# A change to a kernel

A Trainium2 kernel in raw Bass. Each change is traced through the code before it is run; then its result is given, and at the end why.

## The inputs

From the reference program:

~~~python
kernel_name = 'mk_flamingo_gated_d2_seqx_r8_19c38b'
~~~

The reference program's inputs, by name, type and shape:

~~~text
x: float32 [8, 128, 512]
ctx_4096: float32 [8, 128, 512]
mask_1x1xSxS2_ff0: float32 [1, 1, 128, 128]
g_xattn: float32 [2]
g_ffn: float32 [2]
L0_xattn_q_proj_w: float32 [4096, 512]
L0_xattn_k_proj_w: float32 [1024, 512]
L0_xattn_v_proj_w: float32 [1024, 512]
L0_xattn_o_proj_w: float32 [512, 4096]
L0_xattn_q_norm_w: float32 [128]
L0_xattn_k_norm_w: float32 [128]
L0_ffn_up: float32 [16, 32, 128]
L0_ffn_down: float32 [16, 128, 32]
L0_ffn_perm: int32 [512]
L1_xattn_Wt: float32 [128, 128]
L1_xattn_Wp: float32 [128, 128]
L1_xattn_Wg: float32 [128, 128]
L1_xattn_Wz: float32 [128, 16]
L1_xattn_gn_w: float32 [128]
L1_xattn_gn_b: float32 [128]
L1_ffn_gate_w: float32 [8, 512]
L1_ffn_gate_b: float32 [8]
L1_ffn_expert_w: float32 [8, 512, 512]
L1_ffn_expert_b: float32 [8, 512]
~~~

## The kernel

This version passes the check below. Parts that the changes do not touch are left out, as marked.

~~~python
from contextlib import ExitStack
import concourse.bass as bass
from concourse.bass import IndirectOffsetOnAxis
from concourse import mybir
F32 = mybir.dt.float32
F32R = mybir.dt.float32r
I32 = mybir.dt.int32
ALU = mybir.AluOpType
ACT = mybir.ActivationFunctionType
LN_EXP_SET = "natural_log_exp_and_others"
AX_X = mybir.AxisListType.X
P = 128
B = 8
HB = B // 2
D = 512
KT = D // P
T = B * P
HG = 4
G = 8
UNITS = G * B
E = 8
# ... lines 22 to 28 stand in the diff
RSTD, SHIFT, TOKEN = D, D + 1, D + 2
ORDER = (6, 7, 4, 5, 0, 1, 2, 3)
SLOTS = 6
NOWHERE = 1e9
# ... lines 33 to 36 left out
THIRDS = ((0, HB), (HB, HB + 2), (HB + 2, B))
def reached(eng, sem, value):
    if not (isinstance(value, int) and value <= 0):
        eng.wait_ge(sem, value)
def per_block(col, n):
    return col.unsqueeze(2).to_broadcast([P, col.shape[1], n])
def blocks(ap, k=HG):
    return ap.rearrange("p (k n) -> p k n", k=k)
def newton_rsqrt(eng, sem, count, half, seed, tmp, out, three_halves):
    eng.tensor_tensor(tmp, seed, seed, ALU.mult).then_inc(sem, 1)
    eng.wait_ge(sem, count + 1)
    eng.tensor_tensor(tmp, tmp, half, ALU.mult).then_inc(sem, 1)
    eng.wait_ge(sem, count + 2)
    eng.tensor_tensor(tmp, three_halves[:, 0:tmp.shape[1]], tmp, ALU.subtract).then_inc(sem, 1)
    eng.wait_ge(sem, count + 3)
    return eng.tensor_tensor(out, seed, tmp, ALU.mult)
def layernorm_stats(dve, s, b, step, count):
    dve.bn_stats(s.bn[:, b, :], s.x[:, b, :]).then_inc(step, 1)
    dve.wait_ge(step, count + 1)
    return dve.bn_aggr(s.mv[:, b, :], s.bn[:, b, :])
def updates_with_stats(dve, s, update, updated, bn_done, mv_done, xval_done, groups):
    for lo, hi in groups:
        for i in range(lo, hi + 2):
            if i < hi:
                update(i).then_inc(updated, 1)
            if lo + 1 <= i <= hi:
                dve.wait_ge(updated, i)
                dve.bn_stats(s.bn[:, i - 1, :], s.x[:, i - 1, :]).then_inc(bn_done, 1)
            if i >= lo + 2:
                dve.wait_ge(bn_done, i - 1)
                dve.bn_aggr(s.mv[:, i - 2, :], s.bn[:, i - 2, :]).then_inc(mv_done, 1)
        layernorm_var(dve, s, mv_done, hi, slice(lo, hi)).then_inc(xval_done, 1)
def negated_shift(dve, s, cols, rstd, shift):
    return dve.scalar_tensor_tensor(out=shift[:, cols], in0=s.mv[:, cols, 0], scalar=-1.0, in1=rstd[:, cols],
                                    op0=ALU.mult, op1=ALU.mult)
def layernorm_var(dve, s, step, count, cols):
    dve.wait_ge(step, count)
    return dve.tensor_scalar(s.xval[:, cols], s.mv[:, cols, 1], EPS, 0.5, ALU.add, ALU.mult)
# ... lines 75 to 77 left out
    def sb(self, name, shape, dt=F32):
        return self.ctx.enter_context(self.nc.sbuf_tensor(name, shape, dt))
    def sem(self, name):
        self.sems.append(self.nc.alloc_semaphore(name))
        return self.sems[-1]
# ... lines 83 to 85 left out
def project_kv(nc, d, s):
    with ExitStack() as ctx:
# ... lines 88 to 93 left out
        junk = m.sb("kv_junk", [P, D])
# ... lines 95 to 100 left out
        ss = m.sb("k_ss", [P, 2, HG])
        lnss = m.sb("k_lnss", [P, 2, HG])
        seed = m.sb("k_seed", [P, 2, HG])
        val = m.sb("k_val", [P, 2, HG])
        tmp = m.sb("k_tmp", [P, 2, HG])
        rstd = m.sb("k_rstd", [P, 2, HG])
# ... lines 107 to 124 left out
        sumsq_done, ln_done, seed_done = m.sem("k_sumsq"), m.sem("k_ln"), m.sem("k_seeded")
        newton, rstd_done = m.sem("k_newton"), m.sem("k_rstd_done")
# ... lines 127 to 139 left out
        stage = ExitStack()
        block = stage.enter_context(nc.Block())
        @block.sync
        def _(sp):
            for kt in range(KT):
                sp.dma_start(ctx_raw[:, kt, 0:HALF], d.ctxT[:, kt, 0:HALF]).then_inc(first_ld[kt], 16)
                sp.dma_start(w_raw[:, 0, kt, :], d.kv_w[0][:, kt, :]).then_inc(first_ld[kt], 16)
            sp.dma_start(ctx_raw[:, :, HALF:T], d.ctxT[:, :, HALF:T]).then_inc(ctx_ld, 16)
# ... lines 148 to 156 left out
            for i in range(NU):
# ... lines 158 to 163 left out
                if i < NK:
                    sp.wait_ge(kT_copied, i + 1)
                    sp.dma_start(d.kT_scr[4 * w:4 * w + 4, :, b * P:(b + 1) * P].rearrange("g d t -> d g t"),
                                 blocks(kT_st[:, i % 2, :])).then_inc(kT_stored[i % 2], 16)
                else:
                    sp.wait_ge(v_copied, i - NK + 1)
                    sp.dma_start(d.v_scr[4 * (w - 2):4 * (w - 2) + 4, :, b, :].rearrange("g t d -> t g d"),
                                 blocks(v_st[:, i % 2, :])).then_inc(v_stored[i % 2], 16)
                if i == 3 * B + 2:
# ... lines 173 to 177 left out
                    sp.dma_start(s.mask[:, :], d.mask).then_inc(first_ld[2], 16)
# ... lines 179 to 182 left out
        def _(act):
            for kt in range(KT):
                act.wait_ge(first_ld[kt], 32)
                act.activation(ctx_hi[:, kt, 0:HALF], ctx_raw[:, kt, 0:HALF], ACT.Copy).then_inc(ctx_hi_done, 1)
            act.wait_ge(ctx_ld, 16)
            for kt in range(KT):
                act.activation(ctx_hi[:, kt, HALF:T], ctx_raw[:, kt, HALF:T], ACT.Copy).then_inc(ctx_hi_done, 1)
# ... lines 190 to 192 left out
            for i in range(NU):
                if i < NK:
# ... lines 195 to 202 left out
                    last.then_inc(sumsq_done, 1)
                    act.wait_ge(sumsq_done, i + 1)
                    act.activation(lnss[:, i % 2, :], ss[:, i % 2, :], ACT.Ln, bias=s.eps[:, 0:1], scale=1.0 / P)\
                        .then_inc(ln_done, 1)
                    act.wait_ge(ln_done, i + 1)
                    act.activation(seed[:, i % 2, :], lnss[:, i % 2, :], ACT.Exp, scale=-0.5).then_inc(seed_done, 1)
                else:
# ... lines 210 to 213 left out
                    act.activation(v_st[:, i % 2, :], kv_ps[i % 3][:, :], ACT.Copy).then_inc(v_copied, 1)
                if i == NK - 1:
                    act.wait_ge(xval_done, 1)
                    act.activation(xtmp[:, :], xval[:, :], ACT.Ln, scale=2.0).then_inc(xln_ln, 1)
                    act.wait_ge(xln_ln, 1)
                    act.activation(xseed[:, :], xtmp[:, :], ACT.Exp, scale=-0.5).then_inc(xseed_done, 1)
# ... lines 220 to 225 left out
        def _(pool):
            pool.memset(s.c15[:, :], 1.5).then_inc(s.c15_set, 1)
            pool.wait_ge(s.c15_set, 1)
            for i in range(NK):
                pool.wait_ge(sumsq_done, i + 1)
                reached(pool, rstd_done, i)
                pool.tensor_scalar(val[:, i % 2, :], ss[:, i % 2, :], 0.5 / P, 0.5 * EPS, ALU.mult, ALU.add)\
                    .then_inc(newton, 1)
                pool.wait_ge(seed_done, i + 1)
                pool.wait_ge(newton, 4 * i + 1)
                reached(pool, k_scaled, i - 1)
                newton_rsqrt(pool, newton, 4 * i + 1, val[:, i % 2, :], seed[:, i % 2, :], tmp[:, i % 2, :],
                             rstd[:, i % 2, :], s.c15).then_inc(rstd_done, 1)
# ... lines 239 to 242 left out
        def _(dve):
            dve.memset(s.eps[:, :], EPS).then_inc(s.eps_set, 1)
# ... lines 245 to 268 left out
            for i in range(NU):
                w, b = divmod(i, B)
                if i < NK:
                    dve.wait_ge(rstd_done, i + 1)
                    dve.wait_ge(kv_done, i + 1)
                    reached(dve, kT_done, i - 1)
                    dve.tensor_tensor(blocks(k_sb[:, i % 2, :]), blocks(kv_ps[i % 3][:, :]),
                                      per_block(rstd[:, i % 2, :], P), ALU.mult).then_inc(k_scaled, 1)
# ... lines 277 to 292 left out
                if i == HB + B:
                    dve.wait_ge(stats_step, 2 * B)
                    dve.tensor_scalar(xval[:, :], mv[:, :, 1], EPS, 0.5, ALU.add, ALU.mult).then_inc(xval_done, 1)
# ... lines 296 to 308 left out
        def _(pe):
            for i in range(NU):
# ... lines 311 to 316 left out
                tok = slice(b * P, (b + 1) * P)
                for kt in range(KT):
# ... lines 319 to 322 left out
                    hi, lo = w_hi[:, w % 2, kt, :], w_lo[:, w % 2, kt, :]
                    pe.matmul(kv_ps[i % 3][:, :], ctx_hi[:, kt, tok], hi, start=(kt == 0), stop=False)
                    pe.matmul(kv_ps[i % 3][:, :], ctx_lo[:, kt, tok], hi, start=False, stop=False)
                    last = pe.matmul(kv_ps[i % 3][:, :], ctx_hi[:, kt, tok], lo, start=False, stop=(kt == KT - 1))
                last.then_inc(kv_done, 1)
                if 2 <= i < NK + 2:
# ... lines 329 to 333 left out
                    for h in range(HG):
                        last = pe.transpose(kT_ps[n % 2][:, h * P:(h + 1) * P], k_sb[:, n % 2, h * P:(h + 1) * P],
                                            s.ident[:, :])
                    last.then_inc(kT_done, 1)
                if XT0 <= i < XT0 + B:
# ... lines 339 to 341 left out
                    for kt in range(KT):
                        last = pe.transpose(xT_ps[n % 2][:, kt * P:(kt + 1) * P], xln[:, n % 2, kt * P:(kt + 1) * P],
                                            s.ident[:, :])
                    last.then_inc(xT_done, 1)
        stage.close()
        m.clear_sems()
def attention(nc, d, s, block):
    with ExitStack() as ctx:
        m = Mem(nc, ctx)
        wq_raw, wo_raw = s.w_raw[:, 0, :, :], s.w_raw[:, 1, :, :]
        odd_hi, odd_lo = s.at("odd_hi", [P, 2, KT, D], 80, F32R), s.at("odd_lo", [P, 2, KT, D], 96, F32R)
        mv, xln2 = s.mv, s.hid
        wq_hi, wo_hi = [[w[:, i, :, :] for w in (s.w_hi, odd_hi)] for i in range(2)]
        wq_lo, wo_lo = [[w[:, i, :, :] for w in (s.w_lo, odd_lo)] for i in range(2)]
# ... lines 356 to 380 stand in the diff
        v_ld = [m.sem(f"v_ld{i}") for i in range(2)]
        wq_hi_done, wo_hi_done = m.sem("wq_hi_done"), m.sem("wo_hi_done")
        wq_lo_done, wo_lo_done = m.sem("wq_lo_done"), m.sem("wo_lo_done")
        x_step, xval_done = m.sem("x1_step"), s.xval2_done
# ... lines 385 to 395 stand in the diff
        pv_done, oT_hi_done, oT_lo_done = m.sem("pv_done"), m.sem("oT_hi_done"), m.sem("oT_lo_done")
        o_done, acc_done = m.sem("o_done"), m.sem("acc_done")
        s.stage_sems = m.sems
        s.q_done, s.o_done, s.acc_done, s.pT_lo_done, s.oT_lo_done = q_done, o_done, acc_done, pT_lo_done, oT_lo_done
        xT_ps, z_ps = [s.ps[i] for i in (0, 1, 4, 5)], [s.ps[i] for i in (0, 3, 0, 1)]
# ... lines 401 to 410 stand in the diff
            for b in range(2, B):
# ... lines 412 to 426 stand in the diff
                def v_half(c):
                    reached(sp, v_hi_done, 8 * g - 4 + 4 * c)
                    reached(sp, v_lo_done, 8 * g - 4 + 4 * c)
                    sp.dma_start(v_raw[:, 4 * c:4 * c + 4, :], d.v_scr[g, :, 4 * c:4 * c + 4, :])\
                        .then_inc(v_ld[c], 16)
                def kT_half(c):
# ... lines 433 to 456 stand in the diff
                sp.dma_start(dst, src).then_inc(s.gate_ld, 16)
            fill(0)
            sp.wait_ge(s.exp_b_split, 2)
            sp.dma_start(d.exp_b2[0], s.exp_b_hi[:, :].bitcast(F32)).then_inc(s.exp_b_stored, 16)
            sp.dma_start(d.exp_b2[1], s.exp_b_lo[:, :].bitcast(F32)).then_inc(s.exp_b_stored, 16)
            sp.wait_ge(q_done, 8 * G - 8)
            sp.wait_ge(o_done, 8 * G - 8)
            sp.dma_start(s.ctx_nat[:, :, :], d.ctx).then_inc(s.ctx_nat_ld, 16)
        @block.scalar
        def _(act):
            act.wait_ge(qeps_set, 1)
            def oT_split(u, b, g, odd):
                act.wait_ge(pv_done, u + 1)
                reached(act, o_done, u)
                act.activation(oT_hi[:, :], oT_ps[:, :], ACT.Copy).then_inc(oT_hi_done, 1)
            def exps(u, b, g, odd):
                act.wait_ge(max_done, u + 1)
                for h in range(HG):
                    last = act.activation(p_sb[:, b % 2, h * P:(h + 1) * P], p_sb[:, b % 2, h * P:(h + 1) * P],
                                          ACT.Exp, bias=nmax[:, b % 2, h:h + 1],
# ... lines 477 to 485 stand in the diff
                act.activation(pT_hi[:, :], pT_ps[:, :], ACT.Copy).then_inc(pT_hi_done, 1)
            def wq_split(kt):
                def stage(u, b, g, odd):
                    if b or (isinstance(g, int) and g == 0):
                        return
                    act.wait_ge(wq_ld, 16 * g)
                    reached(act, q_done, 8 * g - 8)
                    act.activation(wq_hi[odd][:, kt, :], wq_raw[:, kt, :], ACT.Copy).then_inc(wq_hi_done, 1)
                return stage
            def wo_split(h):
                def stage(u, b, g, odd):
                    if b:
                        return
                    reached(act, wo_ld, 16 * g)
                    reached(act, o_done, 8 * g - 8)
                    act.activation(wo_hi[odd][:, h, :], wo_raw[:, h, :], ACT.Copy).then_inc(wo_hi_done, 1)
                return stage
            def v_split(u, b, g, odd):
# ... lines 504 to 521 stand in the diff
                    act.activation(s.exp_b_hi[:, :], s.exp_b[:, :], ACT.Copy).then_inc(s.exp_b_split, 1)
            def seed_ln2(u, b, g, odd):
                if after(u, b, g, HB - 1):
                    act.wait_ge(xval_done, 1)
                    act.activation(s.xtmp[:, 0:HB], s.xval[:, 0:HB], ACT.Ln, scale=2.0).then_inc(xln_ln, 1)
                    act.wait_ge(xln_ln, 1)
                    act.activation(s.xseed[:, 0:HB], s.xtmp[:, 0:HB], ACT.Exp, scale=-0.5).then_inc(xseed_done, 1)
            def copy_xT(u, b, g, odd):
                if after(u, b, g, HB - 1):
                    act.wait_ge(s.exp_b_stored, 32)
                    for n in (0, 1, 2):
                        act.wait_ge(xT_done, n + 1)
                        act.activation(s.xT2[:, :, n * P:(n + 1) * P], blocks(xT_ps[n][:, :]), ACT.Copy)\
                            .then_inc(xT_copied[1], 1)
            def copy_z(*bs):
                for n in bs:
                    act.wait_ge(s.z_done, n + 1)
                    act.activation(s.z[:, n, :], z_ps[n][:, :], ACT.Copy).then_inc(s.z_copied[1], 1)
            def copy_z01(u, b, g, odd):
                if after(u, b, g, B - 2):
                    copy_z(0, 1)
# ... lines 543 to 551 stand in the diff
                pool.wait_ge(v_hi_done, u + 1)
                pool.tensor_tensor(v_lo[:, b % 4, :], v_raw[:, b, :], v_hi[:, b % 4, :].bitcast(F32), ALU.subtract)\
                    .then_inc(v_lo_done, 1)
            def normalize(u, b, g, odd):
                pool.wait_ge(rsum_done, u + 1)
                pool.tensor_tensor(blocks(p_sb[:, b % 2, :]), blocks(p_sb[:, b % 2, :]),
                                   per_block(rsum[:, b % 2, :], P), ALU.mult).then_inc(p_done, 1)
            def wq_split(kt):
                def stage(u, b, g, odd):
                    if b or (isinstance(g, int) and g == 0):
                        return
                    pool.wait_ge(wq_hi_done, 4 * g - 3 + kt)
                    pool.tensor_tensor(wq_lo[odd][:, kt, :], wq_raw[:, kt, :], wq_hi[odd][:, kt, :].bitcast(F32),
                                       ALU.subtract).then_inc(wq_lo_done, 1)
                return stage
            def wo_split(h):
                def stage(u, b, g, odd):
                    if b:
                        return
                    pool.wait_ge(wo_hi_done, 4 * g + h + 1)
                    pool.tensor_tensor(wo_lo[odd][:, h, :], wo_raw[:, h, :], wo_hi[odd][:, h, :].bitcast(F32),
# ... lines 573 to 584 stand in the diff
            def rstd_ln2(u, b, g, odd):
                if after(u, b, g, HB - 1):
                    pool.wait_ge(xseed_done, 1)
                    newton_rsqrt(pool, xnewton, 0, s.xval[:, 0:HB], s.xseed[:, 0:HB], s.xtmp[:, 0:HB],
                                 s.xrstd[:, 0:HB], s.c15).then_inc(xrstd_done, 1)
                    pool.wait_ge(xrstd_done, 1)
                    pool.wait_ge(q_done, 8 * G - 8)
# ... lines 592 to 599 stand in the diff
            dve.memset(s.ones[:, :], 1.0).then_inc(s.ones_set, 1)
            dve.memset(s.gate_c[:, :, :], 0.0).then_inc(s.ones_set, 1)
            dve.memset(s.zero[:, :], 0.0).then_inc(s.ones_set, 1)
            dve.wait_ge(s.ones_set, 3)
# ... lines 604 to 609 stand in the diff
                dve.wait_ge(oT_hi_done, u + 1)
# ... lines 611 to 633 stand in the diff
                dve.reciprocal(rsum[:, b % 2, :], psum_[:, b % 2, :]).then_inc(rsum_done, 1)
            def pT_split(u, b, g, odd):
                dve.wait_ge(pT_hi_done, u + 1)
                dve.tensor_tensor(pT_lo[:, :], pT_ps[:, :], pT_hi[:, :].bitcast(F32), ALU.subtract)\
                    .then_inc(pT_lo_done, 1)
            def accumulate(u, b, g, odd):
                dve.wait_ge(o_done, u + 1)
                reached(dve, acc_done, u)
                dve.scalar_tensor_tensor(out=s.x[:, b, :], in0=o_ps[b % 2][:, :], scalar=s.tgates[:, 0:1],
                                         in1=s.x[:, b, :], op0=ALU.mult, op1=ALU.add).then_inc(acc_done, 1)
            def x_stats(u, b, g, odd):
                if isinstance(g, int) and g == G - 1:
                    dve.wait_ge(acc_done, u + 1)
                    layernorm_stats(dve, s, b, x_step, 2 * b).then_inc(x_step, 1)
                    if b % HB == HB - 1:
                        layernorm_var(dve, s, x_step, 2 * (b + 1), slice(b + 1 - HB, b + 1)).then_inc(xval_done, 1)
            def split_bias(u, b, g, odd):
                if isinstance(g, int) and g == 0 and b == B - 1:
# ... lines 652 to 654 left out
            def copy_xT(u, b, g, odd):
                if after(u, b, g, HB - 1):
                    dve.wait_ge(s.exp_b_stored, 32)
                    for n in (3,):
                        dve.wait_ge(xT_done, n + 1)
                        dve.tensor_copy(s.xT2[:, :, n * P:(n + 1) * P], blocks(xT_ps[n][:, :])).then_inc(xT_copied[0], 1)
            def normalise_ln2(u, b, g, odd):
                if after(u, b, g, HB - 1):
                    dve.wait_ge(xrstd_done, 1)
                    dve.wait_ge(q_done, 8 * G - 8)
                    dve.wait_ge(o_done, 8 * G - 8)
# ... lines 666 to 701 stand in the diff
                for h in range(HG):
                    last = pe.transpose(pT_ps[:, h * P:(h + 1) * P], p_sb[:, b % 2, h * P:(h + 1) * P],
                                        s.ident[:, :])
                last.then_inc(pT_done, 1)
            def o_proj(u, b, g, odd):
# ... lines 707 to 710 left out
                for h in range(HG):
# ... lines 712 to 716 left out
                    last = pe.matmul(o_ps[b % 2][:, :], oh, wo_lo[odd][:, h, :], start=False, stop=(h == HG - 1))
                last.then_inc(o_done, 1)
            def values(u, b, g, odd):
                pe.wait_ge(pT_lo_done, u + 1)
                pe.wait_ge(v_lo_done, u + 1)
                if isinstance(u, int) and u == 0:
                    pe.wait_ge(mT_copied, 1)
                reached(pe, oT_lo_done, u)
                pe.matmul(oT_ps[:, :], v_hi[:, b % 4, :], pT_hi[:, :], start=True, stop=False)
                pe.matmul(oT_ps[:, :], v_lo[:, b % 4, :], pT_hi[:, :], start=False, stop=False)
                pe.matmul(oT_ps[:, :], v_hi[:, b % 4, :], pT_lo[:, :], start=False, stop=True).then_inc(pv_done, 1)
# ... lines 728 to 735 stand in the diff
                        for kt in range(KT):
                            last = pe.transpose(xT_ps[n][:, kt * P:(kt + 1) * P], xln2[:, n, kt * P:(kt + 1) * P],
                                                s.ident[:, :])
                        last.then_inc(xT_done, 1)
            def z_product(n):
                pe.matmul(z_ps[n][:, :], s.mT[:, :], s.ctx_nat[:, n, :], start=True, stop=True).then_inc(s.z_done, 1)
# ... lines 742 to 748 stand in the diff
            def z2(u, b, g, odd):
                if after(u, b, g, B - 1):
                    pe.wait_ge(xT_copied[1], 1)
                    z_product(2)
            def z3(u, b, g, odd):
                if after(u, b, g, B - 1):
                    pe.wait_ge(xT_copied[1], 2)
# ... lines 756 to 763 stand in the diff
        mv, xval, xseed, xtmp, xrstd = s.mv, s.xval, s.xseed, s.xtmp, s.xrstd
        xshift = m.sb("xshift2", [P, B])
        hid, xln2 = s.hid, s.hid
        xT, yU, xg, yT = s.xT2, s.yU, s.xg, s.yT
# ... lines 768 to 775 left out
        newton, xrstd_done, xshift_done = s.xnewton2, s.xrstd2_done, m.sem("xshift2_done")
# ... lines 777 to 800 left out
        xT_ps, z_ps = [s.ps[i] for i in (0, 1, 4, 5)], {4: s.ps[6], 5: s.ps[7], 6: s.ps[2], 7: s.ps[3]}
        up_ps = [s.pairs[i] for i in (3, 1, 2)]
        yT_ps, g_ps = s.ps[0:2], s.ps[6:8]
        y_ps, p_ps, sm_ps = [s.ps[i] for i in (0, 2, 3)], [s.ps[i] for i in (4, 5, 0, 2)], s.ps[1]
        att_ps = s.ps[6]
        PACKS = 3 * KT
        H1 = slice(HB, B)
        ZA, ZD = (4, 5), (6, 7)
        def pack(k):
            if k < KT:
                return k, slice(0, HALF)
# ... lines 812 to 820 left out
        def _(sp):
            for c in range(2):
                for pair in range(2):
                    if c == 0:
                        sp.wait_ge(xT_copied[1], 2 + pair)
                        reached(sp, xT_copied[0], pair)
                    else:
                        sp.wait_ge(xT_copied[1], 4 + pair)
                        sp.wait_ge(xT_copied[0], 2 + pair)
# ... lines 830 to 842 left out
        def _(act):
            def copy_z(b):
                act.wait_ge(z_done, b + 1)
                act.activation(s.z[:, b, :], z_ps[b][:, :], ACT.Copy).then_inc(z_copied[1], 1)
            copy_z(4)
            act.wait_ge(xval_done, 2)
            act.activation(xtmp[:, H1], xval[:, H1], ACT.Ln, scale=2.0).then_inc(xln_ln, 1)
            act.wait_ge(xln_ln, 2)
            act.activation(xseed[:, H1], xtmp[:, H1], ACT.Exp, scale=-0.5).then_inc(xseed_done, 1)
            def normalise2(b):
                act.activation(xln2[:, b, :], s.x[:, b, :], ACT.Identity, bias=xshift[:, b:b + 1],
                               scale=xrstd[:, b:b + 1]).then_inc(xln_done[2], 1)
            def copy_xT(b):
# ... lines 856 to 858 left out
            def copy_g(b):
                act.wait_ge(g_done, b + 1)
                act.activation(s.g[:, b, :], g_ps[b % 2][:, :], ACT.Copy).then_inc(g_copied, 1)
            def seed3(c):
# ... lines 863 to 865 left out
                act.activation(xln3[:, cols], mv[:, cols, 1], ACT.Ln, bias=s.eps[:, 0:1]).then_inc(xln3_ln, 1)
                act.wait_ge(xln3_ln, c + 1)
                act.activation(xseed[:, cols], xln3[:, cols], ACT.Exp, scale=-0.5).then_inc(xseed3_done, 1)
            def normalise3(c):
                act.wait_ge(xshift3_done, c + 1)
                for b in range(*THIRDS[c]):
                    reached(act, p_done, b - HB + 1)
                    act.activation(xln[:, b % HB, :], s.x[:, b, :], ACT.Identity, bias=xshift[:, b:b + 1],
                                   scale=xrstd[:, b:b + 1]).then_inc(xln3_done, 1)
# ... lines 875 to 881 left out
            for k in range(PACKS):
                toks = pack(k)[1]
# ... lines 884 to 889 left out
            def centre(*bs):
                act.wait_ge(col_step, 3)
                for b in bs:
                    act.activation(s.z[:, b, :], s.z[:, b, :], ACT.Identity, bias=s.nmean[:, b:b + 1]).then_inc(centred, 1)
# ... lines 894 to 908 left out
            act.activation(yln[:, :], yvar[:, :], ACT.Ln, bias=s.eps[:, 0:1]).then_inc(yln_done, 1)
            act.wait_ge(yln_done, 1)
            act.activation(yseed[:, :], yln[:, :], ACT.Exp, scale=-0.5).then_inc(yseed_done, 1)
        @block.gpsimd
        def _(pool):
            def scale_ctx(bs):
                for b in bs:
                    pool.tensor_scalar(ctx_res[:, b, :], s.ctx_nat[:, b, :], s.tgates[:, 1:2], s.tb[:, 0:1],
                                       ALU.mult, ALU.add).then_inc(ctx_scaled, 1)
            def scatter(c, jt):
                lo, hi = THIRDS[c]
                pool.wait_ge(yT_copied, c * KT + jt + 1)
                pool.indirect_dma_start(out=d.yT_scr[c],
                                        out_offset=IndirectOffsetOnAxis(ap=s.perm_col[:, jt:jt + 1], axis=0),
                                        in_=yT[:, jt, lo * P:hi * P], in_offset=None).then_inc(scattered[c], 16)
            def rstd3(c):
# ... lines 925 to 927 left out
                newton_rsqrt(pool, newton3, 3 * c, xval[:, cols], xseed[:, cols], xtmp[:, cols], xrstd[:, cols],
                             s.c15).then_inc(xrstd3_done, 1)
# ... lines 930 to 932 left out
            def add_ctx(*bs):
                for b in bs:
                    pool.wait_ge(ctx_scaled, b + 1)
                    pool.wait_ge(x_done, b + 1)
                    pool.tensor_tensor(ctx_res[:, b, :], s.x[:, b, :], ctx_res[:, b, :], ALU.add).then_inc(res_done, 1)
# ... lines 938 to 965 left out
        def _(dve):
# ... lines 967 to 972 left out
            def copy_xT(b):
                dve.wait_ge(xT_done, b + 1)
                dve.tensor_copy(xT[:, :, b * P:(b + 1) * P], blocks(xT_ps[b % 4][:, :])).then_inc(xT_copied[0], 1)
# ... lines 976 to 994 left out
            for k in range(PACKS):
                jt, toks = pack(k)
# ... lines 997 to 1007 left out
            def product(b):
# ... lines 1009 to 1011 left out
                dve.tensor_tensor_reduce(out=prod[:, b % 2, :], in0=p_ps[b % 4][:, :], in1=s.g[:, b, :],
                                         scale=1.0, scalar=0.0, op0=ALU.mult, op1=ALU.add,
                                         accum_out=row[:, b:b + 1]).then_inc(row_done, 1)
# ... lines 1015 to 1056 left out
        def _(pe):
# ... lines 1058 to 1096 left out
            for k in range(PACKS + 1):
                if k < PACKS:
                    jt, toks = pack(k)
# ... lines 1100 to 1108 left out
                if k:
                    n = k - 1
                    jt, toks = pack(n)
# ... lines 1112 to 1148 left out
def experts(nc, d, s, block):
    with ExitStack() as ctx:
# ... lines 1151 to 1168 left out
        newton, xrstd_done, xshift_done = m.sem("newton4"), m.sem("xrstd4_done"), m.sem("xshift4_done")
# ... lines 1170 to 1187 left out
        def run(stages):
            last = max(-ahead for _, ahead in stages)
            first = max(ahead for _, ahead in stages)
            for i in range(-first, TILES + last):
                for stage, ahead in stages:
                    if 0 <= i + ahead < TILES:
                        stage(i + ahead)
        @block.sync
        def _(sp):
# ... lines 1197 to 1215 left out
        def _(act):
            def seed(c):
# ... lines 1218 to 1249 left out
            def normalise(t):
# ... lines 1251 to 1253 left out
                act.activation(xn[:, t % 2, :], xs[:, slot, 0:D], ACT.Identity, bias=xs[:, slot, SHIFT:SHIFT + 1],
                               scale=xs[:, slot, RSTD:RSTD + 1]).then_inc(xn_done, 1)
# ... lines 1256 to 1264 left out
        def _(pool):
            def rstd(c):
# ... lines 1267 to 1292 left out
        def _(dve):
# ... lines 1294 to 1436 left out
        def _(pe):
# ... lines 1438 to 1533 left out
    d.ident, d.qw, d.kw, d.mask = a["ident"], a["q_norm"], a["k_norm"], a["mask"]
    d.g_xattn, d.g_ffn = a["g_xattn"].to_broadcast([P, 2]), a["g_ffn"].to_broadcast([P, 2])
    d.wq, d.wo = a["wq_l"], a["wo_l"]
# ... lines 1537 to 1559 left out
        s.ps = [s.pairs[i // 2][:, i % 2, :] for i in range(8)]
        m.sb("arena", [P, ARENA // 4])
        arena = nc.sbuf_base - ARENA
        s.at = lambda name, shape, kb, dt=F32: nc.alloc_sbuf_tensor_at(name, shape, dt, offset=arena + 1024 * kb)
        s.x = s.at("x_sb", [P, B, D], 0)
        s.xT_hi, s.xT_lo = s.at("xT_hi", [P, KT, T], 16, F32R), s.at("xT_lo", [P, KT, T], 32, F32R)
# ... lines 1566 to 1574 left out
        s.ident = m.sb("ident_sb", [P, P])
        s.gates, s.tgates = m.sb("gates", [P, 4]), m.sb("tgates", [P, 4])
        s.eps, s.eps_set = m.sb("eps", [P, 1]), m.sem("eps_set")
        s.c15, s.c15_set = m.sb("three_halves", [P, B]), m.sem("three_halves_set")
# ... lines 1579 to 1591 left out
        s.ones, s.steps, s.fold = m.sb("ones", [P, P]), m.sb("steps", [P, EXTRA]), m.sb("fold", [P, E])
# ... lines 1593 to 1597 left out
        s.filled, s.ones_set, s.exp_b_ld = m.sem("filled"), m.sem("ones_set"), m.sem("exp_b_ld")
# ... lines 1599 to 1678 left out
~~~

## The check

Each version is built for the chip and then run in the instruction-level simulator with its race detector on. The run must end, and the outputs must be finite and agree with the reference within bounds. A version can fail by a data race, a semaphore race, a deadlock, NaN or inf, wrong values, a read of memory that it has not written, or a refusal by the build. The simulator fills memory that was never written with NaN and refuses most reads of bytes that still belong to an earlier tile.

## Change 1, to the kernel above

~~~diff
--- before.py
+++ after.py
@@ -22,7 +22,9 @@
 FH = 16
 FD = D // FH
 HALF = 512
+ROWS = 32
 EPS = 1e-5
+QAHEAD = 6
 EXTRA = B - 1
 TILES = E + EXTRA
 ROW = D + 4
@@ -356,25 +358,27 @@
         kT, v_raw, mask = s.kT, s.v_raw, s.mask
         v_hi = m.sb("v_hi", [P, 4, P], F32R)
         v_lo = m.sb("v_lo", [P, 4, P], F32R)
-        junk = m.sb("q_junk", [P, D])
-        q_sb = m.sb("q_sb", [P, 2, D])
-        qT_sb = m.sb("qT_sb", [P, 2, D])
+        sq = s.at("q_sq", [P, HG, HALF], 118)
+        qT_sb = m.sb("qT_sb", [P, 2, HG, HALF])
+        same = m.sb("same_row", [P, ROWS])
+        picked = m.sb("picked", [P, 2 * HB, ROWS])
         p_sb = m.sb("p_sb", [P, 2, D])
         pT_hi = m.sb("pT_hi", [P, D], F32R)
         pT_lo = m.sb("pT_lo", [P, D], F32R)
         oT_hi = m.sb("oT_hi", [P, D], F32R)
         oT_lo = m.sb("oT_lo", [P, D], F32R)
-        ss = m.sb("q_ss", [P, 2, HG])
-        lnss = m.sb("q_lnss", [P, 2, HG])
-        seed = m.sb("q_seed", [P, 2, HG])
-        val = m.sb("q_val", [P, 2, HG])
-        tmp = m.sb("q_tmp", [P, 2, HG])
-        rstd = m.sb("q_rstd", [P, 2, HG])
+        ss = m.sb("q_ss", [P, 2, HG * HB])
+        lnss = m.sb("q_lnss", [P, 2, HG * HB])
+        seed = m.sb("q_seed", [P, 2, HG * HB])
+        val = m.sb("q_val", [P, 2, HG * HB])
+        tmp = m.sb("q_tmp", [P, 2, HG * HB])
+        rstd = m.sb("q_rstd", [P, 2, HG * HB])
         nmax = m.sb("nmax", [P, 2, HG])
         psum_ = m.sb("prob_sum", [P, 2, HG])
         rsum = m.sb("rsum", [P, 2, HG])
         qeps = m.sb("qeps", [P, 1])
-        qeps_set = m.sem("qeps_set")
+        three_halves = m.sb("three_halves_q", [P, HG * HB])
+        qeps_set, three_halves_set = m.sem("qeps_set"), m.sem("three_halves_q_set")
         mT_done, mT_copied = m.sem("mT_done"), s.mT_copied
         wq_ld, wo_ld = m.sem("wq_ld"), m.sem("wo_ld")
         kT_ld = [m.sem(f"kT_ld{i}") for i in range(2)]
@@ -385,11 +389,12 @@
         xln_ln, xseed_done, xnewton, xrstd_done = s.xln2_ln, s.xseed2_done, s.xnewton2, s.xrstd2_done
         xln_done, xT_done, xT_copied = s.xln2_done, s.xT2_done, s.xT2_copied
         v_hi_done, v_lo_done = m.sem("v_hi_done"), m.sem("v_lo_done")
-        q_done, q_scaled = m.sem("q_done"), m.sem("q_scaled")
+        q_done, squared = m.sem("q_done"), m.sem("q_squared")
+        ss_done, same_done, picked_done = m.sem("ss_done"), m.sem("same_row_done"), m.sem("ss_picked")
         sumsq_done, ln_done, seed_done = m.sem("q_sumsq"), m.sem("q_ln"), m.sem("q_seeded")
         newton, rstd_done = m.sem("q_newton"), m.sem("q_rstd_done")
         half_done = m.sem("q_half_done")
-        qT_done, qT_copied = m.sem("qT_done"), m.sem("qT_copied")
+        qT_copied = m.sem("qT_copied")
         s_done, masked, max_done = m.sem("s_done"), m.sem("masked"), m.sem("max_done")
         exp_done, rsum_done, p_done = m.sem("exp_done"), m.sem("rsum_done"), m.sem("p_done")
         pT_done, pT_hi_done, pT_lo_done = m.sem("pT_done"), m.sem("pT_hi_done"), m.sem("pT_lo_done")
@@ -401,10 +406,11 @@
         def after(u, b, g, last):
             return isinstance(g, int) and g == G - 1 and b == last
         q_ps, o_ps = s.ps[0:2], s.ps[2:4]
-        qT_ps, s_ps, pT_ps, oT_ps = s.ps[4], s.ps[5], s.ps[6], s.ps[7]
-        def run(eng, stages):
+        ss_ps, s_ps, pT_ps, oT_ps = s.ps[4], s.ps[5], s.ps[6], s.ps[7]
+        def run(eng, stages, last_stages):
             def step(g, odd, b):
-                for stage, ahead in stages:
+                last = isinstance(g, int) and 8 * g + b >= UNITS - QAHEAD
+                for stage, ahead in last_stages if last else stages:
                     u = 8 * g + b + ahead
                     if not isinstance(u, int) or 0 <= u < UNITS:
                         stage(u, (b + ahead) % B, g + (b + ahead) // B, (odd + (b + ahead) // B) % 2)
@@ -412,15 +418,18 @@
                 step(-1, 1, b)
             for b in range(B):
                 step(0, 0, b)
-            with eng.Fori(0, (G - 2) // 2) as r:
+            with eng.Fori(0, (G - 4) // 2) as r:
                 for b in range(B):
                     step(2 * r + 1, 1, b)
                 for b in range(B):
                     step(2 * r + 2, 0, b)
-            for b in range(B):
-                step(G - 1, 1, b)
+            for g in range(G - 3, G):
+                for b in range(B):
+                    step(g, g % 2, b)
             for b in range(4):
                 step(G, 0, b)
+        def unit_of(b):
+            return b // HB, b % HB, slice(b // HB * HALF, (b // HB + 1) * HALF)
         @block.sync
         def _(sp):
             def loads(g):
@@ -433,24 +442,29 @@
                     reached(sp, s_done, 8 * g - 4 + 4 * c)
                     sp.dma_start(kT[:, c * HALF:(c + 1) * HALF], d.kT_scr[g, :, c * HALF:(c + 1) * HALF])\
                         .then_inc(kT_ld[c], 16)
-                reached(sp, wq_lo_done, 4 * g - 4)
-                sp.dma_start(wq_raw[:, :, :], d.wq[g, :, :, :]).then_inc(wq_ld, 16)
                 reached(sp, wo_lo_done, 4 * g)
                 sp.dma_start(wo_raw[:, :, :], d.wo[g, :, :, :]).then_inc(wo_ld, 16)
-                if isinstance(g, int):
+                if isinstance(g, int) and g == 1:
                     sp.dma_start(s.exp_b[:, :], d.exp_b).then_inc(s.exp_b_ld, 16)
                 v_half(0)
                 kT_half(0)
+                if not (isinstance(g, int) and g == G - 1):
+                    load_wq(g + 1)
                 fill(g)
                 v_half(1)
                 kT_half(1)
+            def load_wq(g):
+                reached(sp, wq_lo_done, 4 * g - 4)
+                sp.dma_start(wq_raw[:, :, :], d.wq[g, :, :, :]).then_inc(wq_ld, 16)
             def fill(e):
                 sp.dma_start(d.sorted_x[e].rearrange("(p k) n -> p (k n)", p=P), d.empty).then_inc(s.filled, 16)
+            load_wq(1)
             for q in range(2):
                 sp.wait_ge(s.v_stored[q], 16 * B)
             loads(1)
-            with sp.Fori(2, G) as g:
+            with sp.Fori(2, G - 1) as g:
                 loads(g)
+            loads(G - 1)
             for dst, src in ((s.gate_w[:, :, :], d.gate_w), (s.gate_b[:, :], d.gate_b), (s.eid[:, :], d.eid),
                              (s.rows_before[:, :], d.rows_before), (s.upto[:, :, :], d.upto), (s.base[:, :], d.base),
                              (s.extra_row[:, :], d.extra_row), (s.token[:, :], d.token), (s.fold[:, :], d.fold)):
@@ -477,9 +491,13 @@
                                           accum_out=psum_[:, b % 2, h:h + 1])
                 last.then_inc(exp_done, 1)
             def qT_copy(u, b, g, odd):
-                act.wait_ge(qT_done, u + 1)
-                reached(act, s_done, u - 1)
-                act.activation(qT_sb[:, b % 2, :], qT_ps[:, :], ACT.Copy).then_inc(qT_copied, 1)
+                c, h, _ = unit_of(b)
+                act.wait_ge(q_done, u + 1)
+                reached(act, s_done, u - h - 4)
+                act.activation(qT_sb[:, c, h, :], q_ps[b % 2][:, :], ACT.Copy).then_inc(qT_copied, 1)
+            def square(u, b, g, odd):
+                reached(act, ss_done, 4 * g + b // 2 - 1)
+                act.activation(sq[:, b % HG, :], q_ps[b % 2][:, :], ACT.Square).then_inc(squared, 1)
             def pT_split(u, b, g, odd):
                 act.wait_ge(pT_done, u + 1)
                 reached(act, pv_done, u)
@@ -504,18 +522,15 @@
                 reached(act, v_ld[b // 4], 16 * g)
                 reached(act, pv_done, u - 3)
                 act.activation(v_hi[:, b % 4, :], v_raw[:, b, :], ACT.Copy).then_inc(v_hi_done, 1)
-            def q_stats(u, b, g, odd):
-                act.wait_ge(q_done, u + 1)
-                reached(act, half_done, u - 1)
-                reached(act, sumsq_done, u)
-                for h in range(HG):
-                    last = act.activation(junk[:, h * P:(h + 1) * P], q_ps[b % 2][:, h * P:(h + 1) * P],
-                                          ACT.Square, accum_out=ss[:, b % 2, h:h + 1])
-                last.then_inc(sumsq_done, 1)
-                act.wait_ge(sumsq_done, u + 1)
-                act.activation(lnss[:, b % 2, :], ss[:, b % 2, :], ACT.Ln, bias=qeps[:, 0:1]).then_inc(ln_done, 1)
-                act.wait_ge(ln_done, u + 1)
-                act.activation(seed[:, b % 2, :], lnss[:, b % 2, :], ACT.Exp, scale=-0.5).then_inc(seed_done, 1)
+            def q_seed(u, b, g, odd):
+                c, h, _ = unit_of(b)
+                if h < HG - 1:
+                    return
+                act.wait_ge(sumsq_done, 4 * g + 2 * c + 2)
+                reached(act, rstd_done, 2 * g + c - 1)
+                act.activation(lnss[:, c, :], ss[:, c, :], ACT.Ln, bias=qeps[:, 0:1]).then_inc(ln_done, 1)
+                act.wait_ge(ln_done, 2 * g + c + 1)
+                act.activation(seed[:, c, :], lnss[:, c, :], ACT.Exp, scale=-0.5).then_inc(seed_done, 1)
             def split_bias(u, b, g, odd):
                 if isinstance(g, int) and g == 0 and b == B - 2:
                     act.wait_ge(s.exp_b_ld, 16)
@@ -543,9 +558,11 @@
             def copy_z23(u, b, g, odd):
                 if after(u, b, g, B - 1):
                     copy_z(2, 3)
-            run(act, [(oT_split, -2), (exps, 0), (copy_z01, 0), (qT_copy, 1), (pT_split, -1), (copy_xT, -4), (copy_z23, -2),
-                      (v_split, 2), (q_stats, 2), (seed_ln2, -3), (split_bias, 0)]
-                + [(wq_split(kt), 7 - kt) for kt in range(KT)] + [(wo_split(h), 4 - h) for h in range(HG)])
+            weights = [(wq_split(kt), 10 - kt) for kt in range(KT)] + [(wo_split(h), 4 - h) for h in range(HG)]
+            run(act, [(oT_split, -2), (qT_copy, 5), (square, 5)] + weights
+                + [(exps, 0), (q_seed, 4), (pT_split, -1), (v_split, 2), (split_bias, 0)],
+                [(oT_split, -2), (qT_copy, 5), (square, 5), (pT_split, -1), (v_split, 2), (exps, 0), (q_seed, 4), (copy_z01, 0),
+                 (copy_xT, -4), (copy_z23, -2), (seed_ln2, -3)])
         @block.gpsimd
         def _(pool):
             def v_split(u, b, g, odd):
@@ -573,12 +590,15 @@
                                        ALU.subtract).then_inc(wo_lo_done, 1)
                 return stage
             def q_rstd(u, b, g, odd):
-                pool.wait_ge(half_done, u + 1)
-                pool.wait_ge(seed_done, u + 1)
-                reached(pool, rstd_done, u)
-                reached(pool, q_scaled, u - 1)
-                newton_rsqrt(pool, newton, 3 * u, val[:, b % 2, :], seed[:, b % 2, :], tmp[:, b % 2, :],
-                             rstd[:, b % 2, :], s.c15).then_inc(rstd_done, 1)
+                c, h, _ = unit_of(b)
+                if h < HG - 1:
+                    return
+                pool.wait_ge(half_done, 2 * g + c + 1)
+                pool.wait_ge(seed_done, 2 * g + c + 1)
+                reached(pool, rstd_done, 2 * g + c)
+                reached(pool, masked, u - 7)
+                newton_rsqrt(pool, newton, 3 * (2 * g + c), val[:, c, :], seed[:, c, :], tmp[:, c, :],
+                             rstd[:, c, :], three_halves).then_inc(rstd_done, 1)
             def normalise_x(n):
                 pool.tensor_scalar(xln2[:, n, :], s.x[:, n, :], mv[:, n, 0:1], s.xrstd[:, n:n + 1],
                                    ALU.subtract, ALU.mult).then_inc(xln_done[0], 1)
@@ -592,8 +612,11 @@
                     pool.wait_ge(o_done, 8 * G - 8)
                     for n in (0, 1):
                         normalise_x(n)
-            run(pool, [(v_split, 2), (normalize, 0), (q_rstd, 2), (rstd_ln2, -3)]
-                + [(wq_split(kt), 7 - kt) for kt in range(KT)] + [(wo_split(h), 4 - h) for h in range(HG)])
+            pool.memset(three_halves[:, :], 1.5).then_inc(three_halves_set, 1)
+            pool.wait_ge(three_halves_set, 1)
+            weights = [(wq_split(kt), 10 - kt) for kt in range(KT)] + [(wo_split(h), 4 - h) for h in range(HG)]
+            run(pool, weights + [(q_rstd, 4), (v_split, 2), (normalize, 0)],
+                [(v_split, 2), (normalize, 0), (q_rstd, 4), (rstd_ln2, -3)])
         @block.vector
         def _(dve):
             dve.memset(qeps[:, :], P * EPS).then_inc(qeps_set, 1)
@@ -604,6 +627,9 @@
             dve.tensor_copy(s.ones_r[:, :], s.ones[:, :]).then_inc(s.ones_set, 1)
             for k in range(EXTRA):
                 dve.memset(s.steps[:, k:k + 1], float(P * (k + 1))).then_inc(s.ones_set, 1)
+            dve.tensor_reduce(same[:, :], s.ident[:, :].rearrange("p (q t) -> p t q", t=ROWS), axis=AX_X, op=ALU.add)\
+                .then_inc(same_done, 1)
+            dve.wait_ge(same_done, 1)
             dve.wait_ge(mT_done, 1)
             dve.tensor_copy(s.mT[:, :], oT_ps[:, 0:P]).then_inc(mT_copied, 1)
             def oT_split(u, b, g, odd):
@@ -611,23 +637,40 @@
                 dve.tensor_tensor(oT_lo[:, :], oT_ps[:, :], oT_hi[:, :].bitcast(F32), ALU.subtract)\
                     .then_inc(oT_lo_done, 1)
             def mask_max(u, b, g, odd):
+                c, bb, _ = unit_of(b)
                 dve.wait_ge(s_done, u + 1)
+                if bb == 0:
+                    dve.wait_ge(rstd_done, 2 * g + c + 1)
                 reached(dve, pT_done, u - 1)
-                dve.tensor_tensor(blocks(p_sb[:, b % 2, :]), blocks(s_ps[:, :]),
-                                  mask[:, :].unsqueeze(1).to_broadcast([P, HG, P]), ALU.add).then_inc(masked, 1)
+                for h in range(HG):
+                    cols = slice(h * P, (h + 1) * P)
+                    last = dve.scalar_tensor_tensor(out=p_sb[:, b % 2, cols], in0=s_ps[:, cols],
+                                                    scalar=rstd[:, c, h * HB + bb:h * HB + bb + 1], in1=mask[:, :],
+                                                    op0=ALU.mult, op1=ALU.add)
+                last.then_inc(masked, 1)
                 dve.wait_ge(masked, u + 1)
                 dve.tensor_reduce(nmax[:, b % 2, :], blocks(p_sb[:, b % 2, :]), axis=AX_X, op=ALU.max,
                                   negate=True).then_inc(max_done, 1)
+            def pick_sums(u, b, g, odd):
+                c, h, _ = unit_of(b)
+                if h % 2 == 0:
+                    return
+                pair = 4 * g + b // 2
+                dve.wait_ge(ss_done, pair + 1)
+                reached(dve, sumsq_done, pair)
+                dve.tensor_tensor(picked[:, :, :], blocks(ss_ps[:, 0:2 * HB * ROWS], 2 * HB),
+                                  same[:, :].unsqueeze(1).to_broadcast([P, 2 * HB, ROWS]), ALU.mult).then_inc(picked_done, 1)
+                dve.wait_ge(picked_done, pair + 1)
+                reached(dve, ln_done, 2 * g + c - 1)
+                dve.tensor_reduce(ss[:, c, (h - 1) * HB:(h + 1) * HB], picked[:, :, :], axis=AX_X, op=ALU.add)\
+                    .then_inc(sumsq_done, 1)
             def q_half(u, b, g, odd):
-                dve.wait_ge(sumsq_done, u + 1)
-                reached(dve, rstd_done, u - 1)
-                dve.tensor_scalar(val[:, b % 2, :], ss[:, b % 2, :], 0.5, 0.5 * P * EPS, ALU.mult, ALU.add)\
-                    .then_inc(half_done, 1)
-            def q_scale(u, b, g, odd):
-                dve.wait_ge(rstd_done, u + 1)
-                reached(dve, qT_done, u - 1)
-                dve.tensor_tensor(blocks(q_sb[:, b % 2, :]), blocks(q_ps[b % 2][:, :]),
-                                  per_block(rstd[:, b % 2, :], P), ALU.mult).then_inc(q_scaled, 1)
+                c, h, _ = unit_of(b)
+                if h < HG - 1:
+                    return
+                dve.wait_ge(sumsq_done, 4 * g + 2 * c + 2)
+                reached(dve, rstd_done, 2 * g + c - 1)
+                dve.tensor_scalar(val[:, c, :], ss[:, c, :], 0.5, 0.5 * P * EPS, ALU.mult, ALU.add).then_inc(half_done, 1)
             def p_recip(u, b, g, odd):
                 dve.wait_ge(exp_done, u + 1)
                 reached(dve, p_done, u - 1)
@@ -666,36 +709,47 @@
                     for n in (2, 3):
                         dve.tensor_scalar(xln2[:, n, :], s.x[:, n, :], mv[:, n, 0:1], s.xrstd[:, n:n + 1],
                                           ALU.subtract, ALU.mult).then_inc(xln_done[1], 1)
-            run(dve, [(oT_split, -2), (mask_max, 0), (normalise_ln2, -4), (q_scale, 1), (p_recip, 0), (pT_split, -1), (q_half, 2),
-                      (accumulate, -2), (copy_xT, -4), (x_stats, -2), (split_bias, 0)])
+            run(dve, [(oT_split, -2), (mask_max, 0), (pick_sums, 4), (q_half, 4), (p_recip, 0), (pT_split, -1),
+                      (accumulate, -2), (x_stats, -2), (split_bias, 0)],
+                [(oT_split, -2), (mask_max, 0), (normalise_ln2, -4), (pT_split, -1), (pick_sums, 4), (q_half, 4),
+                 (p_recip, 0), (accumulate, -2), (copy_xT, -4), (x_stats, -2)])
         @block.tensor
         def _(pe):
             def scores(u, b, g, odd):
-                pe.wait_ge(qT_copied, u + 1)
-                if b % 4 == 0:
-                    reached(pe, kT_ld[b // 4], 16 * g)
+                c, bb, _ = unit_of(b)
+                pe.wait_ge(qT_copied, u - bb + HG)
+                if bb == 0:
+                    reached(pe, kT_ld[c], 16 * g)
                 reached(pe, masked, u)
                 for h in range(HG):
-                    last = pe.matmul(s_ps[:, h * P:(h + 1) * P], qT_sb[:, b % 2, h * P:(h + 1) * P],
+                    last = pe.matmul(s_ps[:, h * P:(h + 1) * P], qT_sb[:, c, h, bb * P:(bb + 1) * P],
                                      kT[:, b * P:(b + 1) * P], start=True, stop=True)
                 last.then_inc(s_done, 1)
             def q_proj(u, b, g, odd):
-                reached(pe, q_scaled, u - 1)
+                c, h, toks = unit_of(b)
+                reached(pe, qT_copied, u - 1)
+                reached(pe, squared, u - 1)
+                head = slice(h * P, (h + 1) * P)
                 for kt in range(KT):
                     if b == 0 and not (isinstance(g, int) and g == 0):
                         pe.wait_ge(wq_lo_done, 4 * g - 3 + kt)
-                    xh, xl = s.xT_hi[:, kt, b * P:(b + 1) * P], s.xT_lo[:, kt, b * P:(b + 1) * P]
-                    pe.matmul(q_ps[b % 2][:, :], xh, wq_hi[odd][:, kt, :], start=(kt == 0), stop=False)
-                    pe.matmul(q_ps[b % 2][:, :], xl, wq_hi[odd][:, kt, :], start=False, stop=False)
-                    last = pe.matmul(q_ps[b % 2][:, :], xh, wq_lo[odd][:, kt, :], start=False, stop=(kt == KT - 1))
+                    hi, lo = wq_hi[odd][:, kt, head], wq_lo[odd][:, kt, head]
+                    xh, xl = s.xT_hi[:, kt, toks], s.xT_lo[:, kt, toks]
+                    pe.matmul(q_ps[b % 2][:, :], hi, xh, start=(kt == 0), stop=False)
+                    pe.matmul(q_ps[b % 2][:, :], hi, xl, start=False, stop=False)
+                    last = pe.matmul(q_ps[b % 2][:, :], lo, xh, start=False, stop=(kt == KT - 1))
                 last.then_inc(q_done, 1)
-            def q_transpose(u, b, g, odd):
-                pe.wait_ge(q_scaled, u + 1)
-                reached(pe, qT_copied, u)
-                for h in range(HG):
-                    last = pe.transpose(qT_ps[:, h * P:(h + 1) * P], q_sb[:, b % 2, h * P:(h + 1) * P],
-                                        s.ident[:, :])
-                last.then_inc(qT_done, 1)
+            def sum_squares(u, b, g, odd):
+                if b % 2 == 0:
+                    return
+                pe.wait_ge(squared, u + 1)
+                pe.wait_ge(s.ones_set, 1)
+                reached(pe, picked_done, 4 * g + b // 2)
+                pair = sq[:, b % HG - 1:b % HG + 1, :].rearrange("p h (b q t) -> p h b q t", q=P // ROWS, t=ROWS)
+                for q in range(P // ROWS):
+                    last = pe.matmul(ss_ps[q * ROWS:(q + 1) * ROWS, 0:2 * HB * ROWS], s.ones[:, 0:ROWS], pair[:, :, :, q, :],
+                                     start=True, stop=True)
+                last.then_inc(ss_done, 1)
             def p_transpose(u, b, g, odd):
                 pe.wait_ge(p_done, u + 1)
                 reached(pe, pT_lo_done, u)
@@ -728,8 +782,9 @@
             def transpose_x(u, b, g, odd):
                 if after(u, b, g, HB - 1):
                     pe.wait_ge(s.z_copied[1], 1)
-                    pe.wait_ge(q_scaled, UNITS)
+                    pe.wait_ge(squared, UNITS)
                     pe.wait_ge(qT_copied, UNITS)
+                    pe.wait_ge(picked_done, UNITS // 2)
                     pe.wait_ge(masked, UNITS)
                     for n in range(HB):
                         pe.wait_ge(xln_done[n // 2], n % 2 + 1)
@@ -742,7 +797,8 @@
             def z01(u, b, g, odd):
                 if after(u, b, g, B - 2):
                     pe.wait_ge(s.ctx_nat_ld, 16)
-                    pe.wait_ge(q_scaled, u + 1)
+                    pe.wait_ge(squared, UNITS)
+                    pe.wait_ge(qT_copied, UNITS)
                     pe.wait_ge(acc_done, u - 2)
                     z_product(0)
                     z_product(1)
@@ -756,8 +812,9 @@
                     z_product(3)
             pe.wait_ge(s.mid_ld, 16 * 10)
             pe.matmul(oT_ps[:, 0:P], s.wt[:, :], s.wzT[:, :], start=True, stop=True).then_inc(mT_done, 1)
-            run(pe, [(scores, 0), (q_proj, 2), (z01, 0), (q_transpose, 1), (p_transpose, -1), (z2, -1), (o_proj, -2),
-                     (transpose_x, -4), (values, -1), (z3, -1)])
+            run(pe, [(scores, 0), (sum_squares, 4), (q_proj, 6), (p_transpose, -1), (o_proj, -2), (values, -1)],
+                [(scores, 0), (sum_squares, 4), (z01, 0), (p_transpose, -1), (z2, -1), (o_proj, -2),
+                 (transpose_x, -4), (values, -1), (z3, -1)])
 def middle(nc, d, s, block):
     with ExitStack() as ctx:
         m = Mem(nc, ctx)
~~~

### Trace

Step 1. Inventory, in diff order.
- Constants: ROWS=32, QAHEAD=6.
- Buffers: `sq` at arena 118 KiB, `qT_sb` [P,2,4,512], `same`, `picked`; statistics tiles widen from 4 to 16 columns; `three_halves` [P,16].
- Semaphores: `squared`, `ss_done`, `same_done`, `picked_done`, `three_halves_set` added; `q_scaled`, `qT_done` removed.
- `ps[4]` becomes `ss_ps`.
- `run` takes `last_stages`; the loop covers g=1..4 and g=5..7 are unrolled.
- SP: `load_wq` moves earlier; exp_b is loaded only at g==1.
- ACT: `qT_copy`, `square`, `q_seed`. Pool: `q_rstd` per half.
- DVE: `same`, scaled `mask_max`, `pick_sums`, `q_half`.
- PE: `scores`, `q_proj`, `sum_squares`; new waits in `transpose_x` and `z01`.

Step 2. Meaning of a unit. `q_proj` now gives q transposed for head h=b%4 and 512 tokens of half c=b//4: stationary wq [128,128], moving x [128,512], one full bank. The product terms hi·xh, hi·xl, lo·xh are kept. `scores` reads `qT_sb[:, c, h, bb*P:...]` for every h and waits `qT_copied >= u-bb+4`. For u=0 that is 4, for u=5 it is 8, for u=63 it is 64. These are exactly the four heads of the half.

Step 3. Do the sums of squares reach the right partition? `pair[:, :, :, q, :]` is [128,2,4,32], 256 columns; `s.ones[:,0:32]` gives M=32 into partitions 32q. The Trainium skill's TensorE page allows output starts 0/32/64/96, with the start selecting the column tile. K stays 128, so only column tiles differ and the four may share a bank. Each start flag clears only its quadrant, and nothing accumulates. `same[p,t]` sums ident over q, so it is 1 where p%32==t. Row p=32q+t then picks token 128b+32q+t. The reduce writes eight columns in order h*4+b, matching `rstd[:, c, h*HB+bb]`. The old q scaling now multiplies the score before the mask, which is algebraically equal.

Step 4. Start, middle and end of the schedule. PE reaches `q_proj(0)` at step -6, which is step(-1,1,2). `sum_squares(1)` falls at -3. `wq_split(0)` for unit 8 falls at step -2: b=(6+10)%8=0, g=-1+2=1, odd=1. The loop runs steps 8..39, and the unrolled groups continue at 40. From step 58 `last_stages` applies: `q_proj(63)` ran at 57; `qT_copy(63)` and `square(63)` run at 58; `sum_squares(63)` and `q_rstd(63)` run at 59. The last weights, unit 56, end at step 55. `x_stats` first matters at unit 56, step 58. `seed_ln2` for unit 59 is at 62, and `z01` at 62. No needed stage is dropped.

Step 5. `qT_sb` reuse: the previous group's last reader of (c,h) is unit u-h-5, and ACT waits `s_done >= u-h-4`. Could that deadlock? At ACT step u with unit u+5 and h=0, the wait is for `scores(u)`. PE does that first in step u, needing `masked >= u` and `qT_copied >= u+1`, both from earlier steps. No cycle.

Step 6. `q_ps[b%2]`: PE waits for `qT_copied` and `squared >= u-1`, covering both ACT readers of that bank. `square` has no q_done wait of its own, but `qT_copy` of the same unit precedes it on ACT and carries `q_done >= u+1`.

Step 7. `sq` slots: pair k overwrites those of pair k-2, and ACT waits `ss_done >= k-1`. `ss_ps`: PE waits `picked_done >= k` before pair k. `picked`: DVE waits `sumsq_done >= k`, so the earlier reduce is complete. `ss[c]`: `ln_done >= n-1` covers Ln of half n-2. DVE's own `q_half` for it is complete because `mask_max` later waited for the rstd made from it.

Step 8. `rstd` for half n is made at step 4n-1 and first used at step 4n, where bb==0 waits `rstd_done >= n+1`. Pool overwrites slot c after `masked >= u-7`; half n-2's last mask unit is u-8. Newton counts are 3n, three increments per call. The slice [P,0:16] would exceed `s.c15` with eight columns; `three_halves` is 16 wide and waited for after its memset. `seed`, `val` and `lnss` all wait for `rstd_done >= n-1`.

Step 9. Cross-engine order inside step u=4n-1. In the main stage list Pool sits in `q_rstd` before `normalize(u)`. It needs DVE `mask_max(u)`, `pick_sums`, `q_half`, and ACT `exps(u)`, `q_seed`. DVE's `mask_max(u)` needs `pT_done >= u-1`, from PE step u-1, whose p_done comes from Pool step u-2. ACT `exps(u)` precedes `q_seed`, and DVE `pick_sums` precedes `p_recip`. `ss_done` needs `square(u+4)` of ACT step u-1. Everything points backwards, so it progresses.

Step 10. Weights. wq(g) splits at steps 8g-10..8g-7, and `q_proj(8g)` is at 8g-6. `load_wq(g+1)` stands behind `kT_half(0)`, which needs `scores(8g-5)`; ACT wants it at step 8g-2. Had it stayed in `loads(g+1)`, behind `kT_half(1)` of g at step 8g-1, it would come too late; the move avoids that. Loads total: wq 1..7, each once. exp_b is loaded once, so the 16-count wait holds.

Step 11. `load_wq(1)` now precedes the `v_stored` waits. Those guard DRAM `v_scr`, while wq_raw was read by engines of the closed block. Yet ACT's write of the odd wq buffer no longer follows the stores through SP's `v_stored` waits. Whether the v staging tile lies under those bytes, or under the `sq` range 118..126 KiB, is in omitted lines. No printed line shows a collision.

Step 12. Tail PSUM. `transpose_x` writes banks 0,1,4,5 after squared 64, qT_copied 64, picked_done 32 and masked 64. `z01` writes banks 0 and 3 after squared and qT_copied 64 and `acc_done >= 60`, so unit 59's bank 3 is read. Its waits on `squared`, `qT_copied` and `acc_done` are met by ACT step 58 and DVE step 61.

Step 13. Operands: `mask_max` takes one PSUM input, an SBUF mask and a [P,1] fp32 scalar, which is legal. `picked` takes one PSUM and one SBUF input. GpSimd touches only SBUF. Stack growth is about 7 to 8 KiB, and the total cannot be formed.

Step 14. Weighing. No fault follows from the printed lines. The riskiest access is ACT's overwrite of `qT_sb` while `scores` reads it, closed by `reached(act, s_done, u - h - 4)`. The remaining doubt is placement: `sq` at 118 KiB and the earlier odd-buffer write. A pass is forecast.

Verdict before the run: it passes the check (chance of passing: 77 in 100).

### Result

The version passed the check. It also gave the right result on a Trainium2 chip.

## Why change 1 passed

A near version deadlocked:

~~~text
DeadlockException: Deadlock detected!
simulate(): machine quiescent with 6 timeline(s) still parked — deadlock:
  The program has branches, so an instruction said to be still to come may never run.
  Core 0: ACT is stuck at I-7909 (FusedRegOps, just before kernel.py:510): wq_ld (Sem138) is 112 and must be >= 128. Everything found on this core that adds to it has run; SP I-1616 (DMACopy, kernel.py:457) is the last in program order.
  Core 0: SP is stuck at I-1645 (DMACopy, kernel.py:442): s_done (Sem163) is 55 and must be >= 56. PE I-4292 (Matmult, kernel.py:724) adds 1 on each pass of its loop, and PE is stuck in that loop at I-5139; 23 more instructions would add to it.
[cut]
~~~

From that version to this one:

~~~diff
--- before.py
+++ after.py
@@ -419,11 +419,12 @@
             for b in range(B):
                 step(0, 0, b)
-            with eng.Fori(0, (G - 2) // 2) as r:
+            with eng.Fori(0, (G - 4) // 2) as r:
                 for b in range(B):
                     step(2 * r + 1, 1, b)
                 for b in range(B):
                     step(2 * r + 2, 0, b)
-            for b in range(B):
-                step(G - 1, 1, b)
+            for g in range(G - 3, G):
+                for b in range(B):
+                    step(g, g % 2, b)
             for b in range(4):
                 step(G, 0, b)
~~~

The easiest place to break is the counted loop. `run` drops a unit past the end only when its number is a Python integer: `if not isinstance(u, int) or 0 <= u < UNITS`. Inside `Fori` the number is symbolic, so every lookahead there must stay below 64 by itself.

This change raises the wq lookahead from `7 - kt` to `10 - kt`. `with eng.Fori(0, (G - 4) // 2) as r` ends at g = 4, step 39, and 39 + 10 = 49. Groups 5 to 7 are unrolled with integer `g`, so the filter discards units of group 8.

The near version looped through g = 6, up to step 55. At step 54 the kt = 0 stage names unit 64, group 8, and `act.wait_ge(wq_ld, 16 * g)` asks for 128. SP loads wq for groups 1 to 7 only, which gives 112: the message's ACT line. ACT then does not reach `pT_split` of unit 53, so PE likely stops in `values` with `s_done` at 55. SP wants 56 for `kT_half(1)` of group 7.

The old lookahead of 7 reached only 62 from step 55, which protected the earlier kernel with its longer loop. The rule comes from the code; the message confirms it.

The trace in hindsight. The forecast was right. Step 4 came nearest: "The loop runs steps 8..39, and the unrolled groups continue at 40", with wq splits ending in time. Recounted, these hold, but it tested only for "No needed stage is dropped", never for a stage running past unit 63 where the filter cannot act. Step 10 counted "wq 1..7, each once", the 112 of the message, without setting it against the largest group the loop can name. The shortened loop was thus listed but its purpose never stated. Step 11 and the space remark in step 13 rested on left-out lines; the pass settles both placement doubts for the simulator, and the build shows that the space sufficed.

To carry over. When a software pipeline's lookahead grows and its bounds filter works only on build-time integers, add the largest lookahead to the last step of the counted loop and check that the unit still exists and that its loads are issued.
